# A change to a kernel

A Trainium2 kernel in Tile. Each change is traced through the code before it is run; then its result is given, and at the end why.

## The inputs

From the reference program:

~~~python
kernel_name = 'mk_perceiver_d2_seqx_r2_80a6e5'
~~~

The reference program's inputs, by name, type and shape:

~~~text
x: float32 [8, 64, 512]
ctx_1024: float32 [8, 1601, 512]
L0_xattn_Wq: float32 [512, 512]
L0_xattn_bq: float32 [512]
L0_xattn_Wk: float32 [512, 512]
L0_xattn_bk: float32 [512]
L0_xattn_Wv: float32 [512, 512]
L0_xattn_bv: float32 [512]
L0_xattn_Wo: float32 [512, 512]
L0_xattn_bo: float32 [512]
L0_attn_W_qkva: float32 [1536, 512]
L0_attn_gamma: float32 [512]
L0_ffn_router_w: float32 [512, 8]
L0_ffn_router_b: float32 [8]
L0_ffn_expert_w: float32 [8, 512, 512]
L0_ffn_expert_b: float32 [8, 512]
L1_xattn_Wk: float32 [512, 512]
L1_xattn_Wv: float32 [512, 512]
L1_xattn_bv: float32 [512]
L1_xattn_Wq: float32 [512, 512]
L1_xattn_bq: float32 [512]
L1_xattn_Wo: float32 [512, 512]
L1_xattn_bo: float32 [512]
L1_attn_Wq: float32 [512, 512]
L1_attn_bq: float32 [512]
L1_attn_Wl: float32 [512, 128]
L1_attn_bl: float32 [128]
L1_attn_Wk: float32 [128, 512]
L1_attn_bk: float32 [512]
L1_attn_Wv: float32 [128, 512]
L1_attn_bv: float32 [512]
L1_attn_Wo: float32 [512, 512]
L1_attn_bo: float32 [512]
L1_ffn_in_proj_w: float32 [1536, 512]
L1_ffn_in_proj_b: float32 [1536]
L1_ffn_out_proj_w: float32 [512, 512]
L1_ffn_out_proj_b: float32 [512]
L1_ffn_ln1_g: float32 [512]
L1_ffn_ln1_b: float32 [512]
L1_ffn_ln2_g: float32 [512]
L1_ffn_ln2_b: float32 [512]
L1_ffn_wg: float32 [512, 8]
L1_ffn_w1: float32 [8, 512, 2048]
L1_ffn_b1: float32 [8, 2048]
L1_ffn_w2: float32 [8, 2048, 512]
L1_ffn_b2: float32 [8, 512]
~~~

## The kernel

This version passes the check below. Parts that the changes do not touch are left out, as marked.

~~~python
from contextlib import ExitStack
import concourse.bass as bass
import concourse.tile as tile
from concourse import mybir
from concourse.bass import ts
from concourse.masks import make_identity
from concourse._compat import with_exitstack
F32 = mybir.dt.float32
AF = mybir.ActivationFunctionType
ALU = mybir.AluOpType
AX = mybir.AxisListType
PSUM = bass.MemoryType.PSUM
B, S, D = 8, 64, 512
NT = 4
DC = 4
# ... lines 16 to 19 left out
CH = [(0, 512), (512, 512), (1024, 512), (1536, 65)]
KC = [(0, 384), (384, 384), (768, 384), (1152, 449)]
SB = [(i * 128, min(128, SK - i * 128)) for i in range(13)]
COLS = {}
# ... lines 24 to 36 left out
def perceiver_kernel(ctx: ExitStack, tc: tile.TileContext, a: dict, out: bass.AP):
# ... lines 38 to 43 left out
    def name(s):
        count[0] += 1
        return f"{s}_{count[0]}"
    def ps(tag, shape=(128, 512), bufs=None):
        n = name(tag)
        return pools["psum"].tile(list(shape), F32, tag=tag, name=n, bufs=bufs)
    def sm(shape, tag, bufs=None):
# ... lines 51 to 61 left out
    def load_w(pool, tag, src, bufs=None):
# ... lines 63 to 75 left out
    def layer_norm(dst, src, g=None, b=None):
# ... lines 77 to 82 left out
        nc.vector.tensor_scalar(dst, src, mv[:, 0:1], rs, ALU.subtract, ALU.mult)
# ... lines 84 to 86 left out
    def transpose_rows(dst, src, scale=None, permute=False):
        for c in range(DC):
            p = ps("pt")
            for t in range(NT):
                nc.tensor.transpose(p[:, ts(t, 128)], src[:, t, ts(c, 128)], ident)
            if permute:
                nc.vector.tensor_copy(
                    dst[:, c, :].rearrange("p (n l) -> p l n", l=B),
                    p.rearrange("p (l n) -> p l n", l=B),
# ... lines 96 to 106 left out
    def linear_T(dst, w, xT, bias=None, boff=0, off0=0):
        for e in range(DC):
            p = ps("pp")
# ... lines 110 to 118 left out
    def evac_max(s, c, n, p, mx, i):
        nc.vector.tensor_scalar(
            s[:, c : c + n], p[:, :n], 1.0, None, ALU.mult, ALU.max, accum_out=mx[:, i : i + 1]
        )
    def softmax_exp(s, mx, scale):
        m = sm([128, 1], "sx_m")
        nc.vector.reduce_max(m, mx, axis=AX.X)
# ... lines 126 to 128 left out
        nc.scalar.activation(s, s, AF.Exp, bias=nm, scale=scale, accum_out=rs)
# ... lines 130 to 132 left out
    def transpose_probs(dst, s):
        for g in range(4):
            blocks = SB[4 * g : 4 * g + 4]
            p = ps("pt")
            for i, (s0, n) in enumerate(blocks):
# ... lines 138 to 154 left out
    def route(logits, iota, n=NT, oh=None, gate=None):
# ... lines 156 to 161 left out
        nc.vector.tensor_scalar(oh, d, 0.0, -float(E), ALU.is_equal, ALU.mult)
# ... lines 163 to 172 left out
    def transpose_small(dst, src):
        p = ps("pt")
# ... lines 175 to 178 left out
    def mm(p, w, m, start=True, stop=True, share=1.0):
        nc.tensor.matmul(p, w, m, start=start, stop=stop)
        n = m.free_size()
        clock[0] += share * max(2 * 0.85 * n, 230.0)
# ... lines 183 to 186 left out
        at = None
        def set(self, later=0.0):
            self.at = clock[0] + later
    def interleave(threads):
# ... lines 191 to 195 left out
        while live:
# ... lines 197 to 200 left out
            try:
                w = next(r[2])
# ... lines 203 to 208 left out
    def scan_norm(t, xn):
# ... lines 210 to 216 left out
        nc.gpsimd.tensor_scalar(nrm, mv[:, 1:2], rs, rs, ALU.mult, ALU.mult)
        nc.gpsimd.tensor_scalar(nrm, nrm, float(D), 1e-24, ALU.mult, ALU.max)
        nc.gpsimd.tensor_tensor(nrm, nrm, half[:, 0:1], ALU.pow)
        nc.gpsimd.tensor_scalar(nrm, nrm, rs, float(D) ** 0.5, ALU.mult, ALU.mult)
        nc.vector.tensor_scalar(xn, x[:, t, :], mv[:, 0:1], nrm, ALU.subtract, ALU.mult)
    def scan_tile(t, w, tile_, bank):
        xn = tile_("xn")
        p = bank()
# ... lines 225 to 232 left out
        def proj(i):
            p = bank()
# ... lines 235 to 245 left out
        nc.vector.tensor_tensor_scan(y, g, proj(1), 0.0, ALU.mult, ALU.add)
# ... lines 247 to 249 left out
        p = bank()
# ... lines 251 to 253 left out
    def fold(w, v, dst, turned, bank):
        for d in range(DC):
            p = bank()
# ... lines 257 to 264 left out
        for i in range(DC):
            for h in range(2):
                p = bank()[:, :256]
# ... lines 268 to 279 left out
    with ExitStack() as st:
        pools["psum"] = st.enter_context(tc.tile_pool(name="psum0", bufs=1, space=PSUM))
        xp = st.enter_context(tc.tile_pool(name="xp", bufs=1))
# ... lines 283 to 286 left out
        kT, kTt = {}, {}
# ... lines 288 to 292 left out
        qbds = [xp.tile([128, DC, 128], F32, tag=f"qbd{i}", name=f"qbd{i}") for i in range(2)]
        W = {}
        dbk = xp.tile([128, 2], F32, tag="dbk", name="dbk")
        def bank(*shape):
            return ps("bk", shape or (128, 512), 7)
# ... lines 298 to 302 left out
        def load_unit(b, u, between=None):
            A = {}
            for i, j in ((0, 0), (0, 1), (1, 0), (1, 1)):
                t = piece()
                k0 = 512 * u + 256 * i
                nc.sync.dma_start(
                    t, a["ctxT"][b, 256 * j : 256 * j + 256, k0 : k0 + 256].rearrange("(c p) s -> p c s", p=128)
                )
                A[i, j] = t
                if between:
                    between.pop(0)()
            S = [piece() for _ in range(4)]
            nc.gpsimd.tensor_add(S[0], A[1, 0], A[1, 1])
            nc.gpsimd.tensor_sub(S[1], S[0], A[0, 0])
            nc.gpsimd.tensor_sub(S[2], A[0, 0], A[1, 0])
            nc.gpsimd.tensor_sub(S[3], A[0, 1], S[1])
            pc[b, u] = (A[0, 0], A[0, 1], S[3], A[1, 1], S[0], S[1], S[2])
# ... lines 320 to 353 left out
        def run(steps):
            for _ in steps:
                pass
        def temp():
            return kvq.tile([128, 512], F32, tag="tm", name=name("tm"), bufs=3)
        def project_k(b, u):
            o = kvp.tile([128, DC, 512], F32, tag="kT", name=name("kT"), bufs=4)
            kT[b, u] = o
            A, Wk = pc[b, u], W["k"]
            def mm(i):
                p = bank()
                for e in range(2):
                    for d in range(2):
                        nc.tensor.matmul(
                            p[:, ts(e, 256)], Wk[i][:, d, ts(e, 128)], A[i][:, d, :], start=(d == 0), stop=(d == 1)
                        )
                return p
            def first(p):
                t = temp()
                for e in range(2):
                    nc.scalar.activation(
                        t[:, ts(e, 256)], p[:, ts(e, 256)], AF.Identity, bias=col("L0_xattn_bk", e)
                    )
                return t
            def mid(p, s, more):
                t = temp()
                if more:
                    for e in range(2):
                        nc.vector.scalar_tensor_tensor(
                            t[:, ts(e, 256)], p[:, ts(e, 256)], dbk[:, e : e + 1], s[:, ts(e, 256)], ALU.add, ALU.add
                        )
                else:
                    nc.vector.tensor_add(t, p, s)
                return t
            def put(i, j, p, s):
                nc.vector.tensor_add(
                    o[:, 2 * j : 2 * j + 2, ts(i, 256)], p.rearrange("p (e s) -> p e s", e=2),
                    s.rearrange("p (e s) -> p e s", e=2),
                )
            return winograd(mm, first, mid, put)
        def project_v(b, u):
            o = [kvq.tile([128, 2, D], F32, tag="vU", name=name("vU"), bufs=10) for _ in range(2)]
            for i in range(2):
                vU[b, u, i] = o[i]
            A, Wv = pc[b, u], W["v"]
            def mm(i):
                p = bank()
                for k in range(2):
                    for d in range(2):
                        nc.tensor.matmul(
                            p[:, ts(k, 256)], A[i][:, d, ts(k, 128)], Wv[i][:, d, :], start=(d == 0), stop=(d == 1)
                        )
                return p
            def first(p):
                t = temp()
                nc.scalar.copy(t, p)
                return t
            def mid(p, s, more):
                t = temp()
                nc.vector.tensor_add(t, p, s)
                return t
            def put(i, j, p, s):
                nc.vector.tensor_add(
                    o[i][:, :, ts(j, 256)], p.rearrange("p (k e) -> p k e", k=2), s.rearrange("p (k e) -> p k e", k=2)
                )
            return winograd(mm, first, mid, put)
        def tail_k(pr):
            o = kvq.tile([128, DC, 2, 65], F32, tag="kTt", name=name("kTt"), bufs=2)
            kTt[pr] = o
            for e in range(DC):
                p = bank()
                for d in range(DC):
                    nc.tensor.matmul(
                        p[:, :130], wk[:, d, ts(e, 128)], tails[pr][:, d].rearrange("p h s -> p (h s)"),
                        start=(d == 0), stop=(d == 3),
                    )
                nc.scalar.activation(
                    o[:, e].rearrange("p h s -> p (h s)"), p[:, :130], AF.Identity, bias=col("L0_xattn_bk", e)
                )
        def tails_v(pr):
            ct = tails[pr]
            done = []
            for e0 in (0, 2):
                p = bank()
                for e in range(2):
                    for d in range(DC):
                        nc.tensor.matmul(
                            p[:, ts(e, 130)], wv[:, d, ts(e0 + e, 128)], ct[:, d].rearrange("p h s -> p (h s)"),
                            start=(d == 0), stop=(d == 3),
                        )
                done.append((e0, p))
            for e0, p in done:
                nc.scalar.copy(ct[:, e0 : e0 + 2].rearrange("p e h s -> p (e h s)"), p[:, :260])
        def tail_v(b):
            v = kvq.tile([128, D], F32, tag="vT", name=name("vT"), bufs=2)
            vT[b] = v
            p = bank()
            for e in range(DC):
                nc.tensor.transpose(p[:65, ts(e, 128)], tails[b // 2][:, e, b % 2, :], ident)
            nc.vector.tensor_copy(v[:65, :], p[:65, :])
        def queries(b):
            q = qbds[b % 2]
            for h in range(4):
# ... lines 457 to 481 stand in the diff
            nc.vector.tensor_scalar_mul(nm, m, -scale)
            rs = sm([128, 2], "sx_rs")
            for i in range(2):
                nc.scalar.activation(s[i], s[i], AF.Exp, bias=nm[:, i : i + 1], scale=scale, accum_out=rs[:, i : i + 1])
            out[ec] = s, rs
        def values(b, k, e):
            if k == 12:
                return vT[b][:65, e : e + 64]
            return vU[b, k // 4, k % 4 // 2][:, k % 2, e : e + 64]
        def attend(b, ec, s, rs, pa, rq):
# ... lines 492 to 503 stand in the diff
                else:
                    nc.vector.tensor_copy(o, v)
                return pT
            def weigh(g, pT):
                kts = SB[2 * g : 2 * g + 2]
                n = kts[0][1]
                for j in range(len(kts)):
                    k = 2 * g + j
                    for i in range(2):
                        mm(
                            pa[64 * i : 64 * i + 64, ec, :], values(b, k, 128 * ec + 64 * i),
# ... lines 515 to 527 stand in the diff
                    old, due = due, [(g, turn(g)) for g in gs]
                    yield 0.6 * COPY
                    for g, pT in old:
                        weigh(g, pT)
                    yield 0.0
                yield 0.3 * COPY
                weigh(*due[0])
            rr = sm([128, 2], "sx_rr")
            nc.vector.reciprocal(rr, rs)
            r0 = 64 * (b % 2)
            for h in range(2):
                nc.vector.tensor_copy(
# ... lines 540 to 549 stand in the diff
                    nc.vector.tensor_copy(o, v)
        def project_o(t, oU, rq):
            wo = []
            for e in range(DC):
                w = piece().rearrange("p a b -> p (a b)") if t < NT - 1 else last_wo[e]
                if t < NT - 1:
                    nc.sync.dma_start(w, a["L0_xattn_Wo"][ts(e, 128), :])
                wo.append(w)
            p = bank()
            for e in range(DC):
                flip(p[:, ts(e, 128)], oU[:, e, :])
            o = xq.tile([128, D], F32, tag="oX", name=name("o"), bufs=2)
            nc.vector.tensor_mul(
                o.rearrange("p (h d) -> p h d", h=16), p.rearrange("p (h d) -> p h d", h=16),
                rq.unsqueeze(2).to_broadcast([128, 16, 32]),
            )
            yield COPY
            p = bank()
            for e in range(DC):
                flip(p[:, ts(e, 128)], o[:, ts(e, 128)])
            oT = xq.tile([128, DC, 128], F32, tag="oX", name=name("oT"), bufs=2)
            for e in range(DC):
                nc.vector.tensor_scalar_add(oT[:, e, :], p[:, ts(e, 128)], col("L0_xattn_bv", e))
            yield COPY
            p = bank()
            for e in range(DC):
                mm(p, oT[:, e, :], wo[e], e == 0, e == 3)
            nc.vector.tensor_add(x[:, t, :], x[:, t, :], p)
        with tc.tile_pool(name="qp", bufs=1) as qp:
            load_kv("k", wk, 0)
            load_unit(0, 0, [lambda: load_kv("k", wk, 1)] + 3 * [lambda: None])
            for h in range(2):
                load_kv("v", wv, h)
            nc.sync.dma_start(x, a["x"].rearrange("(t p) d -> p t d", p=128))
            wq = load_w(qp, "wq", a["L0_xattn_Wq"])
            load_unit(0, 1)
            bo = load_row(qp, "L0_xattn_bo")
            load_tail(0)
            for q in qbds:
                nc.gpsimd.memset(q, 0.0)
            xn = qp.tile([128, NT, D], F32, tag="xn", name="xn")
            xnT = qp.tile([128, DC, D], F32, tag="xnT", name="xnT")
            combine("k", wk)
            nc.vector.tensor_sub(dbk, col2("L0_xattn_bk", 2), col2("L0_xattn_bk", 0))
            run(project_k(0, 0))
            combine("v", wv)
            run(project_v(0, 0))
            for t in range(NT):
                layer_norm(xn[:, t, :], x[:, t, :])
                nc.gpsimd.tensor_add(x[:, t, :], x[:, t, :], bo)
            for c in range(DC):
                p = bank()
                for t in range(NT):
                    nc.tensor.transpose(p[:, ts(t, 128)], xn[:, t, ts(c, 128)], ident)
                if c % 2:
                    nc.scalar.copy(xnT[:, c, :], p)
                else:
                    nc.vector.tensor_copy(xnT[:, c, :], p)
            for e in range(DC):
                p = bank()
                mm_T(p, [wq[:, c, :] for c in range(DC)], e * 128, xnT)
                nc.scalar.activation(qT[:, e, :], p, AF.Identity, bias=col("L0_xattn_bq", e))
        xq = st.enter_context(tc.tile_pool(name="xq", bufs=1))
        queries(0)
        run(project_k(0, 1))
        tail_k(0)
        run(project_v(0, 1))
# ... lines 617 to 636 stand in the diff
        for b in range(B):
            if b == 1:
                zero = sm([128, 64], "zero", 1)
                nc.gpsimd.memset(zero, 0.0)
                for s in range(SLOTS):
                    nc.sync.dma_start(
                        xsd[ts(s, 128), :].rearrange("p (r c) -> p r c", c=64), zero.unsqueeze(1).to_broadcast([128, 8, 64])
                    )
            if b == B - 1:
                for i in (2, 1, 0, 3):
                    for c in range(0, DC, 2):
                        if i in (1, 2):
                            w = [piece().rearrange("p a b -> p (a b)") for _ in range(2)]
                        else:
                            w = kvq.tile([128, 2, D], F32, tag="vU", name=name("wl"), bufs=10)
                            w = [w[:, 0, :], w[:, 1, :]]
                        for k in range(2):
                            src = a["L0_xattn_Wo"] if i == 3 else a["L0_attn_W_qkva"][:, ts(i, D)]
                            nc.sync.dma_start(w[k], src[ts(c + k, 128), :])
                        (last_wo if i == 3 else w_scan[i]).extend(w)
                c3 = piece().rearrange("p a b -> p (a b)")
                nc.sync.dma_start(c3[:, :384], a["cst"][:, CTRI : CTRI + 384])
                tri0, ones0, iota0 = [c3[:, ts(i, 128)] for i in range(3)]
                nc.vector.tensor_mul(c3[:, 384:], iota0, ident)
                line = sm([128, 1], "sl_line", 1)
                nc.vector.reduce_sum(line, c3[:, 384:], axis=AX.X)
                steps = sm([128, NT], "sl_steps", 1)
                nc.vector.tensor_scalar_mul(steps, iota0[:, :NT], 128.0)
                rw0 = sm([128, DC, E], "rw0", 1)
                nc.sync.dma_start(rw0, a["L0_ffn_router_w"].rearrange("(p c) e -> p c e", c=DC))
                rb0 = sm([128, E], "rb0", 1)
                nc.sync.dma_start(rb0, a["L0_ffn_router_b"].partition_broadcast(128))
            if b % 2 == 0:
                oU = xq.tile([128, DC, 128], F32, tag="oX", name=name("oU"), bufs=2)
                rq = sm([128, 16], "rq")
            if b == B - 1:
                break
# ... lines 674 to 712 stand in the diff
            nc.vector.bn_stats(st_, x[:, t, :])
            mv = sm([128, 2], "ln_mv")
            nc.vector.bn_aggr(mv, st_)
            rs = sm([128, 1], "ln_rs")
            rsqrt(rs, mv[:, 1:2])
            nc.vector.tensor_scalar(
                xr.rearrange("p (c q) -> p c q", c=DC), x[:, t, :].rearrange("p (q c) -> p c q", c=DC),
                mv[:, 0:1], rs, ALU.subtract, ALU.mult,
            )
            yield NORM
            p = bank()
            for c in range(DC):
                flip(p[:, ts(c, 128)], xr[:, ts(c, 128)])
            nc.scalar.copy(xT, p)
            yield COPY
            p = bank()
            for c in range(DC):
                mm(p[:, :E], xT[:, ts(c, 128)], rw0[:, c, :], c == 0, c == 3)
            lg = sm([128, 1, E], "lg0", 2)
            nc.vector.tensor_add(lg[:, 0, :], p[:, :E], rb0)
            route(lg, iota0, 1, ohs[:, t : t + 1, :], gates[:, t : t + 1])
            nc.vector.tensor_scalar_mul(wgt[:, t, :], ohs[:, t, :], gates[:, t : t + 1])
            yield 2500.0
            routes[t].set()
        routes = [Event() for _ in range(NT)]
        ready = [Event() for _ in range(DC)]
        turned = [Event() for _ in range(DC)]
        xr = []
        def scan_route(t, bank, start=None):
            tiles = [free[t][:, i, :] for i in range(4)]
            if start:
                yield start
            else:
                scan_norm(t, tiles[0])
                yield NORM + 600.0
            xr.append(tiles[3])
            places = dict(xn=tiles[0], xnT=tiles[1], g=tiles[2], y=tiles[0])
            yield from scan_tile(t, w_scan, places.pop, bank)
            yield from route_tile(t, tiles[3], tiles[1], bank)
        def last_scores():
# ... lines 753 to 763 stand in the diff
                yield from attend(B - 1, ec, *last[ec], pa, rq)
                turned[ec].set()
            keep(B - 1, pa, oU)
            yield 1.5 * COPY
            yield from project_o(NT - 1, oU, rq)
            yield from scan_route(NT - 1, bank)
        def places():
            for t in (0, 1, 2, 3):
                yield routes[t]
            rank, total = bank()[:, : NT * E].rearrange("p (t e) -> p t e", e=E), bank()[:, :E]
            for t in range(NT):
                mm(rank[:, t:, :], tri0 if t == 0 else ones0, ohs[:, : NT - t, :] if t else ohs, t == 0, t == NT - 1)
            for t in range(NT):
                mm(total, ones0, ohs[:, t, :], t == 0, t == NT - 1)
            work = xq.tile([128, D], F32, tag="oX", name="work", bufs=2)
            full = work[:, : E * NT].rearrange("p (e k) -> p e k", e=E)
            nc.vector.tensor_tensor(
                full, total.unsqueeze(2).to_broadcast([128, E, NT]), steps.unsqueeze(1).to_broadcast([128, E, NT]), ALU.is_gt
            )
            used, upto = work[:, 32:40], work[:, 40:48]
            nc.vector.reduce_sum(used, full, axis=AX.X)
            nc.vector.tensor_tensor_scan(upto, ones0[:, :E], used, 0.0, ALU.mult, ALU.add)
            nc.vector.tensor_sub(used, upto, used)
            place = work[:, 64:96].rearrange("p (t e) -> p t e", e=E)
            nc.vector.scalar_tensor_tensor(
                place, used.unsqueeze(1).to_broadcast([128, NT, E]), 128.0, rank, ALU.mult, ALU.add
            )
            nc.vector.tensor_mul(place, place, ohs)
            pos = work[:, 96 : 96 + NT]
            nc.vector.reduce_sum(pos, place, axis=AX.X)
            nc.vector.tensor_copy(posi, pos)
            scatters = []
            for t in range(NT):
                i = nc.gpsimd.indirect_dma_start(
                    xsd, bass.IndirectOffsetOnAxis(ap=posi[:, t : t + 1], axis=0), free[t][:, 3, :], None
                )
                for other in scatters:
                    tc.declare_no_dep(i.ins, other.ins, reason="no two tokens have the same place")
                scatters.append(i)
            past = work[:, 128 : 128 + SLOTS * E].rearrange("p (s e) -> p s e", e=E)
            nc.vector.tensor_tensor(
                past, upto.unsqueeze(1).to_broadcast([128, SLOTS, E]),
                iota0[:, :SLOTS].unsqueeze(2).to_broadcast([128, SLOTS, E]), ALU.is_le,
            )
            whose = work[:, 256 : 256 + SLOTS]
            nc.vector.reduce_sum(whose, past, axis=AX.X)
            nc.vector.tensor_scalar(whose, whose, float(E - 1), 128.0, ALU.min, ALU.mult)
            nc.vector.tensor_scalar(wrow, whose, line, None, ALU.add)
        wqk = big("wqk", tag="one")
        wqk_b = sm([128, DC], "wqk_b", 1)
        def key_tile(nm, src=None):
            t = kvp.tile([128, DC, 512], F32, tag="kT", name=name(nm), bufs=4)
            if src is not None:
                nc.sync.dma_start(t, src.rearrange("(c p) e -> p c e", p=128))
            return t
        w_q = key_tile("wq1", a["L1_xattn_Wq"])
        def fold_qk():
            yield ready[3]
            w_k, turned_ = key_tile("wk1", a["L1_xattn_Wk"]), key_tile("wqT")
            yield 5000.0
            yield from fold([w_q[:, c, :] for c in range(DC)], [w_k[:, c, :] for c in range(DC)], wqk, turned_, bank)
            p = bank()
            for e in range(DC):
                for d in range(DC):
                    mm(p[:, e : e + 1], w_k[:, d, ts(e, 128)], col("L1_xattn_bq", d), d == 0, d == 3)
            nc.vector.tensor_copy(wqk_b, p[:, :DC])
        for t in range(NT - 1):
            scan_norm(t, free[t][:, 0, :])
        interleave(
            [(0, last_scores()), (1, last_tile()), (2, places()), (9, fold_qk())]
            + [(3 + t, scan_route(t, bank, turned[t + 1])) for t in range(NT - 1)]
# ... lines 835 to 837 left out
    wp = [ctx.enter_context(tc.tile_pool(name=f"wp{n}", bufs=n, reuse_waits="tile")) for n in (4, 10)]
    rings = [wp[1]] * 10 + [wp[0]] * 4
    def ring_tile():
        r = rings.pop(0)
        rings.append(r)
# ... lines 843 to 860 left out
    def row(nm, pool=None, bufs=3):
        r = (pool or md).tile([128, D], F32, tag="row", name=name("row"), bufs=bufs)
# ... lines 863 to 880 left out
    def add_cols(dst, p, nm, k=0):
        c0 = COLS[nm][0] + k
        nc.vector.tensor_add(
            chunks(dst), chunks(p), cols[:, c0 : c0 + DC].unsqueeze(2).to_broadcast([128, DC, 128])
# ... lines 885 to 887 left out
    def flip_tile(v):
        p = ps("pt")
# ... lines 890 to 892 left out
    x_in = [Event() for _ in range(NT)]
    q_in = [Event() for _ in range(NT)]
    s_in = [Event() for _ in range(NT)]
    x_mid = [Event() for _ in range(NT)]
    x_out = [Event() for _ in range(NT)]
    xns, probs1 = {}, {}
    def slots():
# ... lines 900 to 909 left out
        def turn(s):
            xsT[s] = t2("xsT")
            nc.scalar.copy(xsT[s], flip_tile(xs[s]))
# ... lines 913 to 919 left out
        for s in range(2):
            turn(s)
            yield 0.0
        for s in range(SLOTS):
            p = ps("pp")
# ... lines 925 to 933 left out
            if s + 2 < SLOTS:
                turn(s + 2)
# ... lines 936 to 938 left out
        gs = [t2("g") for _ in range(NT)]
        for t in range(NT):
            nc.gpsimd.indirect_dma_start(gs[t], None, ysd, bass.IndirectOffsetOnAxis(ap=posi[:, t : t + 1], axis=0))
        for t in range(NT):
            nc.vector.scalar_tensor_tensor(x[:, t, :], gs[t], gates[:, t : t + 1], x[:, t, :], ALU.mult, ALU.add)
# ... lines 944 to 951 left out
    def fold_vo():
        turned = big("wvT")
        wn["vo"] = big("wvo")
        yield from fold(wn["v"], wn["o"], wn["vo"], turned, lambda: ps("pp"))
        folded.set(COPY)
        p = ps("pa")
# ... lines 958 to 961 left out
    def expert_bias():
        p = ps("pa")
# ... lines 964 to 967 left out
        for t in range(NT):
            p = ps("pa")
# ... lines 970 to 973 left out
    def queries1(t):
# ... lines 975 to 977 left out
        if t == 0:
            qkT.append(big("qkT"))
        yield COPY
        p = ps("pp")
# ... lines 982 to 990 left out
    def context(bp, c):
        kts = []
        for h in range(2):
# ... lines 994 to 1000 left out
            kts.append(k)
        return kts
    def scores1(bp):
        yield q_in[bp]
        s = ml.tile([128, SK], F32, tag="s", name=name("s"))
        mx = sm([128, 4], "mx")
        for c, (c0, n) in enumerate(CH):
            if clock[0] < held[0]:
                yield held[0] - clock[0]
            p = ps("psc")
            if c < 3:
                kts = sooner.pop((bp, c)) if (bp, c) in sooner else context(bp, c)
            else:
                kt = ml.tile([128, 2, DC, n], F32, tag="ct", name=name("ct"))
                for h in range(2):
                    nc.sync.dma_start(
                        kt[:, h], a["ctxT"][2 * bp + h, :, c0 : c0 + n].rearrange("(c p) s -> p c s", p=128)
                    )
                kts = [[kt[:, h, d, :] for d in range(DC)] for h in range(2)]
            for d in range(DC):
                for h in range(2):
                    mm(
                        p[64 * h : 64 * h + 64, :n], kt_q(bp, d, h), kts[h][d],
                        d == 0, d == 3, 0.5,
                    )
            evac_max(s, c0, n, p, mx, c)
# ... lines 1027 to 1030 left out
        probs1[bp] = s, softmax_exp(s, mx, scale)
# ... lines 1032 to 1035 left out
    def latent_weights():
# ... lines 1037 to 1051 left out
        nc.vector.tensor_scalar(m16, m16, -1.0, 1e30, ALU.add, ALU.mult)
# ... lines 1053 to 1057 left out
    def attend1(bp):
# ... lines 1059 to 1064 left out
        acc = ps("pa")
        def load(c):
            c0, n = CH[c]
            if c < 3:
                cts = []
                for h in range(2):
                    k = []
                    for j in range(2):
                        ct = ring_tile()
                        c1 = c0 + 256 * j
                        nc.sync.dma_start(ct, a["ctx"][2 * bp + h, c1 : c1 + 256, :].rearrange("(k p) d -> p k d", p=128))
                        k += split(ct)
                    cts.append(k)
                return cts
            ct = ring_tile()
            for h in range(2):
                nc.sync.dma_start(ct[:n, h, :], a["ctx"][2 * bp + h, c0:, :])
            return [[ct[:, h, :]] for h in range(2)]
        def turn(c):
            blocks = SB[4 * c : 4 * c + 4]
            r = blocks[0][1]
            p = ps("pt")
            for i, (s0, _) in enumerate(blocks):
                flip(p[:r, ts(i, 128)], s[:, s0 : s0 + r])
            pT = t1("pT")
            w = len(blocks) * 128
            if c % 2:
                nc.scalar.copy(pT[:r, :w], p[:r, :w])
            else:
                nc.vector.tensor_copy(pT[:r, :w], p[:r, :w])
            return pT
        nxt = turn(0)
        yield COPY
        for c in range(4):
            pT, cts = nxt, load(c)
            if c < 3:
                nxt = turn(c + 1)
            r = SB[4 * c][1]
            for i in range(len(SB[4 * c : 4 * c + 4])):
                for h in range(2):
                    mm(
                        acc[64 * h : 64 * h + 64, :], pT[:r, 128 * i + 64 * h : 128 * i + 64 * h + 64], cts[h][i][:r],
# ... lines 1107 to 1117 left out
        p = ps("pp")
# ... lines 1119 to 1126 left out
    def latent(t):
# ... lines 1128 to 1132 left out
        p = ps("pp")
# ... lines 1134 to 1137 left out
        p = ps("pp")
# ... lines 1139 to 1141 left out
        p = ps("pp")
        proj_tile(p, [lw["kv"][:, 0, :]], ltT)
        kT = t2("kT")
        add_cols(kT, p, "L1_attn_bk")
        p = ps("pp")
# ... lines 1147 to 1150 left out
        banks = [ps("psc") for _ in range(2)]
        for e in range(DC):
            for b in range(2):
                for h in range(4):
                    r = slice(32 * h, 32 * h + 32)
                    k = slice(128 * e + 64 * b, 128 * e + 64 * b + 64)
                    o = 64 * (h % 2)
                    mm(banks[h // 2][o : o + 64, k], qT[r, k], kT[r, k], share=0.5)
        held[0] = clock[0] + 3.2 * COPY
        pbs, pTs = [], []
        for i in range(2):
# ... lines 1162 to 1172 left out
            pbs.append(pb)
        yield SMALL
        for i in range(2):
            p = flip_tile(pbs[i])
            pT = t2("pT")
            if i:
                nc.scalar.copy(pT, p)
            else:
                nc.vector.tensor_copy(pT, p)
            pTs.append(pT)
            yield 1.6 * COPY
        banks = [ps("pp") for _ in range(2)]
        for i in range(2):
            for e in range(DC):
                for b in range(2):
                    r = slice(64 * b, 64 * b + 64)
                    mm(
                        banks[b][64 * i : 64 * i + 64, ts(e, 128)], vr[r, 128 * e + 64 * i : 128 * e + 64 * i + 64],
                        pTs[i][r, ts(e, 128)], share=0.5,
                    )
        oT = t2("oT")
        for b in range(2):
            for h in range(4):
                r = slice(32 * h, 32 * h + 32)
# ... lines 1197 to 1203 left out
        p = ps("pp")
# ... lines 1205 to 1212 left out
        if t == NT - 1:
            latents.close()
            wp.append(ctx.enter_context(tc.tile_pool(name="wp2", bufs=14, reuse_waits="tile")))
# ... lines 1216 to 1236 left out
    x_t = [Event() for _ in range(3)]
    def group(v, g):
        return v.rearrange("p (l n) -> p l n", l=B)[:, :, 16 * g : 16 * g + 16]
    def part(v, c0, c1):
        return v.rearrange("p (g m) -> p g m", g=4)[:, :, c0:c1]
    def mha():
# ... lines 1243 to 1247 left out
        for k, (c0, c1) in enumerate(SPAN):
            if k:
                yield x_t[k]
            for i in range(2):
                if k == 0 and i == 1:
                    yield crossed
                    dst.append(big("kT"))
                m = c1 - c0
                es = 1 if m < 64 else 2
                for e0 in range(0, DC, 4 // es):
                    p = ps("pp")
                    for e in range(e0, e0 + 4 // es):
                        o = p[:, ts(e - e0, 4 * m)].rearrange("p (g m) -> p g m", g=4)
                        for c in range(DC):
                            mm(o, w[i][c][:, ts(e, 128)], part(mh["x"][:, c, :], c0, c1), c == 0, c == 3)
                    b0 = COLS["L1_ffn_in_proj_b"][0] + 4 * i + e0
                    n = 4 // es
                    nc.vector.tensor_add(
                        dst[i][:, e0 : e0 + n, :].rearrange("p e (g m) -> p e g m", g=4)[:, :, :, c0:c1],
# ... lines 1267 to 1271 left out
        def value(g):
            p = ps("pp")
# ... lines 1274 to 1277 left out
            vr.append(v)
        oT = big("oT")
        pbs = []
        def score(g):
            p = ps("psc")
# ... lines 1283 to 1295 left out
            pbs.append(pb)
        def turn(g):
            pT = t2("pT")
            nc.scalar.copy(pT, flip_tile(pbs[g]))
            return pT
        def weigh(g, pT):
            p = ps("pa")
            for h in range(4):
                mm(p[:, ts(h, 128)], vr[g][:, ts(h, 128)], pT[:, ts(h, 128)])
            for h in range(4):
                nc.scalar.activation(
                    group(oT[:, h, :], g), p[:, ts(h, 128)].rearrange("p (l n) -> p l n", l=B),
                    AF.Identity, bias=col("L1_ffn_in_proj_b", 8 + h),
                )
# ... lines 1310 to 1314 left out
        pT0 = turn(0)
        score(3)
        value(2)
        pT1 = turn(1)
        weigh(0, pT0)
        value(3)
        pT2 = turn(2)
        weigh(1, pT1)
        pT3 = turn(3)
        weigh(2, pT2)
        weigh(3, pT3)
        mh["o"], mh["wo"] = oT, wo
    biased, asked, folded = [Event() for _ in range(3)]
# ... lines 1328 to 1348 left out
    def affine_norm(dst, src, g, b, tmp=None):
# ... lines 1350 to 1356 left out
        nc.vector.scalar_tensor_tensor(tmp, src, mv[:, 0:1], g, ALU.subtract, ALU.mult)
        return lambda: nc.vector.scalar_tensor_tensor(dst, tmp, rs, b, ALU.mult, ALU.add)
# ... lines 1359 to 1361 left out
    def out_rows(t):
        p = ps("pp")
# ... lines 1364 to 1373 left out
    def logits(t):
        if t in (0, NT - 1):
            plg[t] = ps("pa", (128, NT, 16, E))
# ... lines 1377 to 1382 left out
    for step in (
        (out_rows, 0), (out_rows, 1), (out_rows, 2), (turn_rows, 0), (out_rows, 3), (turn_rows, 1), (logits, 0),
        (turn_rows, 2), (logits, 1), (logits, 2), (turn_rows, 3), (logits, 3),
    ):
        step[0](step[1])
    tri, ones = cst[:, CTRI : CTRI + 128], cst[:, CONE : CONE + 128]
    oh, gate, slot = sm([128, NT, E], "rt_oh4", 1), sm([128, NT], "rt_g4", 1), sm([128, NT], "slot", 1)
    def places(t0, t1):
# ... lines 1391 to 1395 left out
        p = ps("pa", (128, k, n, E))
# ... lines 1397 to 1410 left out
        nc.vector.tensor_scalar(over, loc, float(CAP), 1e4, ALU.is_ge, ALU.mult)
        s = slot[:, t0:t1]
        nc.vector.tensor_scalar(s, idx, float(E), float(CAP), ALU.add, ALU.mult)
# ... lines 1414 to 1417 left out
    halves = [slice(0, 64), slice(64, 128)]
# ... lines 1419 to 1426 left out
    def dispatch2(q, t0=0, t1=NT):
        p = ps("pp")
# ... lines 1429 to 1448 left out
    def first2(q, j):
# ... lines 1450 to 1452 left out
        p = ps("psc")
# ... lines 1454 to 1469 left out
    def second2(q, j):
        if j == 0:
            pys[q] = ps("pa")
# ... lines 1473 to 1480 left out
    def combine2(q, t):
        p = ps(("pp", "pt")[t % 2])
        mm(p, dT[:, q, ts(t, 128)], yes[q])
        nc.vector.scalar_tensor_tensor(y1[:, t, :], p, gate[:, t : t + 1], y1[:, t, :], ALU.mult, ALU.add)
# ... lines 1485 to 1493 left out
    sums = []
    for q in range(E // 2):
# ... lines 1496 to 1516 left out
        if q == E // 2 - 1:
            for t in range(NT):
                p = ps(("pp", "pt")[t % 2])
                mm(p, ident, y1[:, t, :], True, False)
                sums.append(p)
# ... lines 1522 to 1533 left out
def _constants():
# ... lines 1535 to 1537 left out
    c[:, CMASK : CMASK + 128] = np.where(i[:, None] // B == i[None, :] // B, 0.0, -1e30)
# ... lines 1539 to 1542 left out
def kernel(**inputs):
    import numpy as np
    import concourse.bacc as bacc
    from concourse.bass_utils import run_bass_kernel_spmd
    inp = {k: np.asarray(v) for k, v in inputs.items()}
    host = {
        "x": np.ascontiguousarray(inp["x"].reshape(B * S, D)),
# ... lines 1550 to 1566 left out
    o = nc.dram_tensor("out_0_dram", (B * S, D), F32, kind="ExternalOutput").ap()
# ... lines 1568 to 1570 left out
    return r.results[0]["out_0_dram"].reshape(B, S, D)
~~~

## The check

Each version is built for the chip and then run in the instruction-level simulator with its race detector on. The run must end, and the outputs must be finite and agree with the reference within bounds. A version can fail by a data race, a semaphore race, a deadlock, NaN or inf, wrong values, a read of memory that it has not written, or a refusal by the build. The simulator fills memory that was never written with NaN and refuses most reads of bytes that still belong to an earlier tile. Tile gives a tile its slot at its first write; tiles of one tag take their slots in the order in which the code first writes them, while other ready work may be reordered; a deadlock over slots is found when the kernel is built.

## Change 1, to the kernel above

~~~diff
--- before.py
+++ after.py
@@ -457,25 +457,31 @@
                 nc.gpsimd.tensor_copy(
                     q[32 * h : 32 * h + 32, :, ts(h % 2, 64)], qT[32 * h : 32 * h + 32, :, ts(b, 64)]
                 )
-        def scores(b, ec, out):
+        def evacuate(pieces, s, mx):
+            for i, c0, n, p in pieces:
+                nc.vector.tensor_scalar(
+                    s[i][:, c0 : c0 + n], p, 1.0, None, ALU.mult, ALU.max,
+                    accum_out=mx[:, i, c0 // 512 : c0 // 512 + 1],
+                )
+            pieces.clear()
+        def scores(b, ec, out, pause=False):
             s = [xq.tile([128, SK], F32, tag="s", name=name("s"), bufs=4) for _ in range(2)]
             mx = sm([128, 2, 4], "mx")
-            for c in (0, 2):
-                pieces = []
-                for c0, n in CH[c : c + 2]:
-                    k = kT[b, c0 // 512] if n == 512 else kTt[b // 2]
-                    for i in range(2):
-                        p = bank()
-                        r = slice(64 * i, 64 * i + 64)
-                        mm(p[:, :n], qbds[b % 2][r, ec, :], k[r, ec, :] if n == 512 else k[r, ec, b % 2, :], share=0.5)
-                        pieces.append((i, c0, n, p))
-                for i, c0, n, p in pieces:
-                    nc.vector.tensor_scalar(
-                        s[i][:, c0 : c0 + n], p[:, :n], 1.0, None, ALU.mult, ALU.max,
-                        accum_out=mx[:, i, c0 // 512 : c0 // 512 + 1],
-                    )
-                if c == 0:
+            pieces = []
+            def piece_of(i, c):
+                c0, n = CH[c]
+                k = kT[b, c0 // 512] if n == 512 else kTt[b // 2]
+                p = (pa[:, ec, :] if (i, c) == (1, 3) and not pause else bank())[:, :n]
+                r = slice(64 * i, 64 * i + 64)
+                mm(p, qbds[b % 2][r, ec, :], k[r, ec, :] if n == 512 else k[r, ec, b % 2, :], share=0.5)
+                pieces.append((i, c0, n, p))
+            for group_ in (((0, 0), (1, 0), (0, 1), (1, 1)), ((0, 2), (1, 2), (0, 3), (1, 3))):
+                for i, c in group_:
+                    piece_of(i, c)
+                if pause and group_[0][1] == 0:
+                    evacuate(pieces, s, mx)
                     yield 2500.0
+            evacuate(pieces, s, mx)
             m = sm([128, 2], "sx_m")
             nc.vector.reduce_max(m, mx, axis=AX.X)
             nm = sm([128, 2], "sx_nm")
@@ -492,12 +498,15 @@
             def turn(g):
                 kts = SB[2 * g : 2 * g + 2]
                 n = kts[0][1]
-                pT = xq.tile([128, 2, 2, 128], F32, tag="pT", name=name("pT"), bufs=6)
+                if g == 6:
+                    pT = s[0][:, :256].rearrange("p (k i q) -> p k i q", k=1, i=2)
+                else:
+                    pT = xq.tile([128, 2, 2, 128], F32, tag="pT", name=name("pT"), bufs=6)
                 p = bank(128, 2, 2, 128)
                 for k, (s0, _) in enumerate(kts):
                     for i in range(2):
                         flip(p[:n, k, i, :], s[i][:, s0 : s0 + n])
-                o = pT[:n, : len(kts)].rearrange("p k i q -> p (k i q)")
+                o = (s[0][:n, :256] if g == 6 else pT[:n, : len(kts)].rearrange("p k i q -> p (k i q)"))
                 v = p[:n, : len(kts)].rearrange("p k i q -> p (k i q)")
                 if g % 2:
                     nc.scalar.copy(o, v)
@@ -515,13 +524,12 @@
                             pT[:n, j, i, :], k == 0, k == 12, 0.5,
                         )
             if b < B - 1:
-                for gs in (range(4), range(4, 7)):
-                    due = [(g, turn(g)) for g in gs]
-                    yield
-                    for g, pT in due:
-                        weigh(g, pT)
-                    if gs[0] == 0:
-                        yield
+                due = [(g, turn(g)) for g in range(4)]
+                yield
+                due += [(g, turn(g)) for g in range(4, 7)]
+                yield
+                for g, pT in due:
+                    weigh(g, pT)
             else:
                 due = []
                 for gs in ((0, 1), (2, 3), (4, 5), (6,)):
@@ -540,10 +548,10 @@
                     rq[r0 : r0 + 64, 4 * ec : 4 * ec + 4].rearrange("p (i h) -> p i h", h=2)[:, :, h],
                     rr[64 * h : 64 * h + 64, :],
                 )
-        def keep(b, pa, oU):
+        def keep(b, pa, oU, ec=slice(None)):
             for h in range(4):
-                o = oU[32 * h : 32 * h + 32, :, ts(b % 2, 64)]
-                v = pa[32 * h : 32 * h + 32, :, ts(h % 2, 64)]
+                o = oU[32 * h : 32 * h + 32, ec, ts(b % 2, 64)]
+                v = pa[32 * h : 32 * h + 32, ec, ts(h % 2, 64)]
                 if h % 2:
                     nc.scalar.copy(o, v)
                 else:
@@ -617,20 +625,21 @@
         load_unit(0, 2)
         run(project_k(0, 2))
         got = {}
+        pa = ps("pa", (128, DC, 128))
         run(scores(0, 0, got))
         tails_v(0)
         tail_v(0)
-        run(project_v(0, 2))
         oU = rq = None
         def products(b):
-            yield from project_k(b, 0)
-            yield from project_v(b, 0)
-            load_unit(b, 1)
-            yield from project_v(b, 1)
-            yield from project_k(b, 1)
-            load_unit(b, 2)
-            yield from project_k(b, 2)
-            yield from project_v(b, 2)
+            if b < B:
+                load_unit(b, 0)
+                yield from project_k(b, 0)
+                yield from project_v(b, 0)
+                load_unit(b, 1)
+                yield from project_v(b, 1)
+                yield from project_k(b, 1)
+                load_unit(b, 2)
+                yield from project_k(b, 2)
         ctx.enter_context(tc.manual_schedule(engines={mybir.EngineType.PE}))
         ahead = iter(())
         last_wo, w_scan = [], [[], [], []]
@@ -674,39 +683,37 @@
             queries(b + 1)
             if b % 2:
                 load_tail((b + 1) // 2)
-            load_unit(b + 1, 0)
-            fill = products(b + 1)
             def project(n):
                 for _ in range(n):
+                    next(fill)
+            for i, _ in enumerate(project_v(b, 2)):
+                if i > 1:
                     next(ahead, None)
-                    next(fill)
-            pa = ps("pa", (128, DC, 128))
-            for ec, (na, nb, nc_, nd) in enumerate(((2, 3, 2, 3), (2, 3, 2, 3), (1, 3, 2, 3), (2, 3, 3, 5))):
+            run(ahead)
+            fill = products(b + 1)
+            for ec, (na, nb, nc_) in enumerate(((0, 1, 1), (6, 1, 2), (6, 2, 2), (8, 3, 3))):
                 att = attend(b, ec, *got.pop(ec), pa, rq)
-                sc = scores(b, ec + 1, got) if ec < 3 else scores(b + 1, 0, got)
+                project(na)
                 next(att)
-                project(na)
                 if ec == 2:
                     if b % 2:
                         tail_k((b + 1) // 2)
                     else:
                         tail_v(b + 1)
-                for step in (sc, att) if ec == 2 else (att, sc):
-                    next(step)
                 project(nb)
                 next(att)
                 project(nc_)
                 if ec == 3 and b % 2:
                     tails_v((b + 1) // 2)
                 run(att)
-                run(sc)
-                if ec == 3:
-                    keep(b, pa, oU)
-                    if b % 2:
-                        tail_v(b + 1)
-                        ahead = project_o(b // 2, oU, rq)
-                project(nd)
+                keep(b, pa, oU, ec)
+                run(scores(b, ec + 1, got) if ec < 3 else scores(b + 1, 0, got))
+            if b % 2:
+                tail_v(b + 1)
+                ahead = project_o(b // 2, oU, rq)
             run(fill)
+        run(project_v(B - 1, 2))
+        run(ahead)
         free = [big("free") for _ in range(NT)]
         def route_tile(t, xr, xT, bank):
             st_ = sm([128, 6], "ln_st")
@@ -753,11 +760,10 @@
             for ec in range(1, DC):
                 if ec > 1:
                     yield turned[ec - 2]
-                yield from scores(B - 1, ec, last)
+                yield from scores(B - 1, ec, last, True)
                 ready[ec].set(4500.0)
         last = got
         def last_tile():
-            pa = ps("pa", (128, DC, 128))
             for ec in range(DC):
                 if ec:
                     yield ready[ec]
~~~

### Trace

1. Hunks in order.
   - `scores`: up to eight pieces before one evacuation. Piece (1,3) goes into `pa[:, ec, :65]` unless `pause` is set.
   - `turn`: g == 6 lands in `s[0][:, :256]` instead of a `pT` slot.
   - `attend` (b < B-1): all seven turns come before any weigh.
   - `keep`: gains an `ec` index.
   - Prologue: one `pa` for the whole phase; `project_v(0, 2)` is removed there.
   - `products`: loads unit 0 itself and drops `project_v(b, 2)`.
   - Main loop: new step counts, `project_v(b, 2)` at the start of each b, `scores` after `keep`.
   - After the loop: `project_v(B - 1, 2)`.
   - `last_scores` passes True, and `last_tile` loses its own `pa`.

2. PSUM space. Tag `bk` has 7 slots and `pa` has 1, which makes 8 banks. Without pause, the groups give (0,0),(1,0),(0,1),(1,1),(0,2),(1,2),(0,3) from `bank()`, seven in all, and (1,3) from `pa`. With pause, four go out, are evacuated, and four follow. Up to seven banks can be held together, and then the seventh needs every older `bk` tile released. Older readers are Vector or Scalar copies that do not depend on these seven, even if a suspended product still holds a bank. No slot cycle appears.

3. Does the piece in `pa` damage an accumulation? The matmul has start=True, and the Trainium skill's PSUM page says this clears the written bits of the whole bank over the quadrants written, not the data. Trip ec=0: `run(att)` ends both groups (k=12), `keep(b, pa, oU, 0)` copies column block 0, then `scores(b, 1)` writes `pa[:, 1, :65]`. Trip ec=3: `scores(b + 1, 0)` writes block 0, kept three trips earlier. No group is open at any of these points. The next `weigh` begins each half with `k == 0`. The halves are partitions 0-63 and 64-127, separate quadrants, so their starts do not clear each other.

4. Last batch. `scores(7, 0)` at b=6 used `pa` block 0 and `evacuate` was traced before it returned. `last_scores` uses only `bank()`, so nothing clears `pa` bits while `last_tile` accumulates across yields. The full `keep(B - 1, pa, oU)` reads blocks 0..3, whose data survives later starts. `pa` in `last_tile` and `scores` resolves to the prologue's tile; no printed line rebinds it there.

5. g == 6. `kts = SB[12:14]` is one block (1536, 65). The view of 256 columns is [128,1,2,128]; the copy writes rows 0-64 of s[0] columns 0-255, and `v` has 2*128 = 256 columns. Are those columns still wanted? They are blocks 0 and 1, read by the flips of `turn(0)`, traced earlier, so the copy waits for them. `turn(6)` reads columns 1536-1600, which are untouched. `weigh` reads `pT[:65, 0, i, :]`, exactly the written rows. `turn(0..5)` fill six `pT` slots of six. The closing line is `bufs=6` together with the g == 6 branch.

6. Lifetime of `s` (4 slots). s[0] now lives until `weigh(6)`. In the loop two are in `attend`, and two come in `scores` after it ends. In the last batch, `scores(7, 2)` yields on `turned[0]`, set after attend 0 has finished. Four suffice.

7. `keep` with an integer: `oU[32h.., ec, 64 cols]` and `pa[32h.., ec, 64 cols]` are both [32, 64]. In `evacuate` the accumulator columns are c0 // 512 = 0..3 for both i, so `mx` is whole before `reduce_max`. Vector reading PSUM is legal, and so is each Scalar copy.

8. How many steps has a product? `winograd` is left out. The old sums are 10+10+9+13 = 42 over six products, hence 7 each for seven products. The new sums are 2+9+10+14 = 35 over five: k0 1-7, v0 8-14, v1 15-21, k1 22-28, k2 29-35. `next(fill)` has no default; 35 yields do not exhaust it.

9. `kT` (4 slots). kT[b,0..2] live until `scores(b, 3)`, traced at the end of ec=2, when the count is 21. kT[b+1,0] is the fourth; k1 begins at step 22, after that release. k2 begins at 29. The counts fit exactly.

10. Is kT[b+1,2] complete when `scores(b + 1, 0)` reads it? The count is 35 there, k2's seventh yield, while the old code stood at 37. If `winograd` does its last `put` before its last yield, all four quadrants are written. If a put followed it, `run(fill)` would write after the read. The body is left out, so the printed lines cannot settle this. A yield after each of seven finished products agrees with the count, and so do the exact boundaries at 21 and 35.

11. `vU` (10 slots). During attend(b): six of b plus v0 and v1 of b+1, which is ten. `project_v(b + 1, 2)` then takes slots released by b. At B-1: 4 + 4 for `wl` + 2 = 10, with `wl` first written before v2, in code order. Its DMAs wait only for batch 6. `vU[b, 2, i]` is set by the call before any `values(b, 8..11)`; for b=7 `run(project_v(B - 1, 2))` precedes `last_tile`.

12. Pieces. At B-1, eight for `w_scan` and one for `c3` are requested while the seven operands of pc[7,2] await `project_v(7, 2)`. The slot count is left out. Even if these DMAs wait, the matmuls that release pc do not depend on them: `wl` is separate, Vector work can be reordered, and PE comes next to the product. No cycle is visible.

13. `project_o` runs in `ahead` beside `project_v(b, 2)`: i = 2..6 gives five advances over two yields, and `run(ahead)` is a safe close. In `oX`, o, oT and only then the new oU at `keep(b, .., 0)` take the two slots in turn. Temps: `project_v(b, 2)` ends before `fill` starts, so only one product uses `tm` at a time.

14. Tails. `tail_k` at ec=2 precedes `scores(b + 1, 0)` and precedes `tails_v`, which overwrites the raw tail. `tail_v(b + 1)` for odd b follows all of attend(b). Both vT slots are right.

15. Weighing. No fault is certain. The riskiest new access is the read of kT[b+1,2] at exactly step 35, supported by the count but not by a visible body; failing there would most likely be an unwritten read. The next riskiest, the score piece in `pa`, is closed by `keep(b, pa, oU, ec)` standing before `run(scores(...))`. The forecast is a pass.

Verdict before the run: it passes the check (chance of passing: 77 in 100).

### Result

The version passed the check. It also gave the right result on a Trainium2 chip.

## Why change 1 passed

A near version failed with a data race:

~~~text
PsumBankConflict: PSUM bank conflict (core 0): PE WRITE(bk_131_557) and the earlier PE WRITE(bk_131_557) both use PSUM bank 4, partitions 0-31, and nothing orders them: the earlier instruction is PE instruction #194 and engine PE is only synchronized with PE instructions through #188. PSUM collision: two Tensor Engine matmuls from different row tiles (stationary operands at SBUF partitions 64 and 0, tiling mode 64x128) write the same PSUM bank quadrant (partitions 0-127 and 0-127) without ordering. The PE array runs different row tiles of one tiling mode concurrently; on trn2 this is NRT error 1004 (PSUM_COLLISION) at 4 or more fp32 columns per matmul and silently wrong sums at 1-2 columns.
[cut]
~~~

From that version to this one:

~~~diff
--- before.py
+++ after.py
@@ -468,18 +468,13 @@
             s = [xq.tile([128, SK], F32, tag="s", name=name("s"), bufs=4) for _ in range(2)]
             mx = sm([128, 2, 4], "mx")
-            pieces, shared = [], []
+            pieces = []
             def piece_of(i, c):
                 c0, n = CH[c]
                 k = kT[b, c0 // 512] if n == 512 else kTt[b // 2]
-                if n == 512:
-                    p = bank()
-                else:
-                    if not shared:
-                        shared.append(bank())
-                    p = shared[0][:, ts(i, n)]
+                p = (pa[:, ec, :] if (i, c) == (1, 3) and not pause else bank())[:, :n]
                 r = slice(64 * i, 64 * i + 64)
                 mm(p, qbds[b % 2][r, ec, :], k[r, ec, :] if n == 512 else k[r, ec, b % 2, :], share=0.5)
                 pieces.append((i, c0, n, p))
-            for group_ in (((0, 0), (1, 0), (0, 1), (1, 1)), ((0, 2), (1, 3), (1, 2), (0, 3))):
+            for group_ in (((0, 0), (1, 0), (0, 1), (1, 1)), ((0, 2), (1, 2), (0, 3), (1, 3))):
                 for i, c in group_:
                     piece_of(i, c)
@@ -554,8 +549,8 @@
                     rr[64 * h : 64 * h + 64, :],
                 )
-        def keep(b, pa, oU):
+        def keep(b, pa, oU, ec=slice(None)):
             for h in range(4):
-                o = oU[32 * h : 32 * h + 32, :, ts(b % 2, 64)]
-                v = pa[32 * h : 32 * h + 32, :, ts(h % 2, 64)]
+                o = oU[32 * h : 32 * h + 32, ec, ts(b % 2, 64)]
+                v = pa[32 * h : 32 * h + 32, ec, ts(h % 2, 64)]
                 if h % 2:
                     nc.scalar.copy(o, v)
@@ -631,4 +626,5 @@
         run(project_k(0, 2))
         got = {}
+        pa = ps("pa", (128, DC, 128))
         run(scores(0, 0, got))
         tails_v(0)
@@ -696,5 +692,4 @@
             run(ahead)
             fill = products(b + 1)
-            pa = ps("pa", (128, DC, 128))
             for ec, (na, nb, nc_) in enumerate(((0, 1, 1), (6, 1, 2), (6, 2, 2), (8, 3, 3))):
                 att = attend(b, ec, *got.pop(ec), pa, rq)
@@ -712,6 +707,6 @@
                     tails_v((b + 1) // 2)
                 run(att)
+                keep(b, pa, oU, ec)
                 run(scores(b, ec + 1, got) if ec < 3 else scores(b + 1, 0, got))
-            keep(b, pa, oU)
             if b % 2:
                 tail_v(b + 1)
@@ -770,5 +765,4 @@
         last = got
         def last_tile():
-            pa = ps("pa", (128, DC, 128))
             for ec in range(DC):
                 if ec:
~~~

The deciding rule comes from the message and the Trainium skill's PSUM page: two Tensor Engine matmuls from different row tiles of one tiling mode must not write one bank quadrant unordered. `r = slice(64 * i, 64 * i + 64)` puts the pieces of i=0 and i=1 on row tiles 0 and 64, and each writes partitions 0-127.

The near version gave both 65-column tail pieces one bank through `p = shared[0][:, ts(i, n)]`. Disjoint columns do not help. The message reports `bk_131_557`, bank 4, stationary operands at partitions 64 and 0; the earlier write is PE #194, while PE is synchronized with its own instructions only through #188. The pair is likely (1,3) and (0,3), whose matmuls had only (1,2) between them.

Here seven pieces take separate `bank()` tiles and the eighth, (1,3), takes `pa[:, ec, :]`. That bank has other PE writers, the `weigh` matmuls. `keep(b, pa, oU, ec)` now stands before `run(scores(...))`: its Vector and Scalar reads follow `weigh`, and the piece follows those reads because Tile orders two engines on one bank. The next `weigh` likewise follows the Vector read in `evacuate`. The (1,3) start clears written bits only while no group is open. The paused calls for the last batch never use `pa`, so `last_tile` can accumulate across its yields.

The trace in hindsight. The forecast was right. Step 3 decided it for the shared `pa` bank: closed groups, `keep` before `scores`, data surviving a start. It argued from written bits only; no step asked whether row tiles 0 and 64 could meet in one bank, the near version's fault. Step 2 counted seven `bank()` pieces plus `pa` without drawing that use from it.

The sums 42 and 35, the old count 37, ten `vU` tiles and five advances recount correctly.

Steps 8, 9, 10 and 13 rested on the left-out `winograd`, and step 12 on the unseen slot count of `piece`. The pass settles for the checker that kT[b+1,2] is written in time and that no slot cycle exists.

To carry over. When a change moves 64-row matmuls between PSUM banks, list every PE writer of each bank with its row tile and tiling mode; where writers of one tiling mode from different row tiles meet in one bank quadrant, give them separate banks or order the writes, for example by a read by another engine between them that Tile orders; disjoint columns do not order them.
